# A change to a kernel

A Trainium2 kernel in raw Bass. Each change is traced through the code before it is run; then its result is given, and at the end why.

## The inputs

From the reference program:

~~~python
kernel_name = 'mk_adj_resnorm_d2_adj_r2_55b89d'
~~~

The reference program's inputs, by name, type and shape:

~~~text
x: float32 [8, 1024, 384]
adj: float32 [8, 1024, 1024]
L0_gnn_wq: float32 [384, 384]
L0_gnn_bq: float32 [384]
L0_gnn_wk: float32 [384, 384]
L0_gnn_bk: float32 [384]
L0_gnn_wv: float32 [384, 384]
L0_gnn_bv: float32 [384]
L0_gnn_wo: float32 [384, 384]
L0_gnn_bo: float32 [384]
L0_gnn_w1: float32 [384, 1536]
L0_gnn_b1: float32 [1536]
L0_gnn_w2: float32 [1536, 384]
L0_gnn_b2: float32 [384]
L0_gnn_alpha1: float32 [384]
L0_gnn_gamma1: float32 [384]
L0_gnn_alpha2: float32 [384]
L0_gnn_gamma2: float32 [384]
L1_gnn_Wq: float32 [384, 384]
L1_gnn_bq: float32 [384]
L1_gnn_Wk: float32 [384, 384]
L1_gnn_bk: float32 [384]
L1_gnn_Wv: float32 [384, 384]
L1_gnn_bv: float32 [384]
L1_gnn_beta: float32 []
~~~

## The kernel

This version passes the check below. Parts that the changes do not touch are left out, as marked.

~~~python
from contextlib import ExitStack
import concourse.bass as bass
from concourse import mybir
F32 = mybir.dt.float32
F32R = mybir.dt.float32r
ALU = mybir.AluOpType
ACT = mybir.ActivationFunctionType
P = 128
B, N, D = 8, 1024, 384
FF = 1536
QT = N // P
KT = D // P
CH = 512
NC = N // CH
TPC = CH // P
FT = FF // P
HEADS = (8, 12)
HD = (D // HEADS[0], D // HEADS[1])
GROUP = (2, 4)
VCOL = (64, 32)
RMS_EPS, LN_EPS = 1e-6, 1e-5
MASKED = -9e15
BIG = 3.0e38
STEPS = [QT * h for h in HEADS]
STEP0 = [0, STEPS[0]]
NSTEP = sum(STEPS)
GROUPS = [STEPS[l] // GROUP[l] for l in (0, 1)]
GROUP0 = [0, GROUPS[0]]
NGROUP = sum(GROUPS)
QK = 2 * KT
UNITS = ([("x", k, 0) for k in range(KT)] + [("qk", u, 0) for u in range(2)] + [("v", t, 0) for t in range(TPC - 1)]
         + [("x", k, 1) for k in range(KT)] + [("v", TPC - 1, 0)] + [("qk", u, 1) for u in range(2)]
         + [unit for j in range(QT - TPC) for unit in (("qk", 2 + j, 0), ("qk", 2 + j, 1), ("v", TPC + j, 1))])
PROJ = len(UNITS)
SPLIT = PROJ - QT
TR = 2 * NC * KT
HU = NC * FT
LAST = 4
YS = HU - LAST - 1
ROOTS = 4 * QT
AHEAD = 3
TS = AHEAD + 1
PV_PARTS = (1, 4)
PTS = 8
AS = 2
ADJ_USES = QT // AS
STAT_LAG, LN_LAG = 1, 3
def done(kind, i, c):
    return UNITS.index((kind, i, c)) + 1
def bank_of(l, n):
    return ((7, 4, 5, 6, 0, 1, 2, 3) if l == 1 else (2, 3, 0, 1, 4, 5, 6, 7))[n % 8]
def head_pieces(layer, m):
    hd, out, d = HD[layer], [], m * P
    while d < (m + 1) * P:
        n = min(hd - d % hd, (m + 1) * P - d)
        out.append((d - m * P, d // hd, d % hd, n))
        d += n
    return out
def head_tile(layer, h):
    return ((h + 1) * HD[layer] - 1) // P
def stack_copies(layer, is_k):
    if layer == 0:
        return [(0, 1, 0), (0, 1, 48), (1, 2, 0), (1, 2, 48)] if is_k else [(0, 0, 0), (1, 0, 48)]
    return [(0, 1, 0), (0, 1, 32), (1, 1, 64)] if is_k else [(0, 0, 0), (1, 0, 32), (0, 0, 64)]
HELPED = (5, 12)
def stack_dmas(layer, m, is_k):
    out = []
    for row, h, off, n in head_pieces(layer, m):
        for part, blk, at in stack_copies(layer, is_k):
            queue = int((len(out) + 1) * HELPED[0] // HELPED[1] > len(out) * HELPED[0] // HELPED[1])
            out.append((row, n, part, blk, h, at + off, queue))
    return out
def stack_sem(layer, m, is_k):
    return 2 if (layer, m, is_k) == (1, KT - 1, 1) else is_k
def staged(layer, m, s, queue):
    tiles = [(l, i) for l in range(layer + 1) for i in range(KT if l < layer else m + 1)]
    return 16 * sum(d[-1] == queue for l, i in tiles for w in range(2) if stack_sem(l, i, w) == s
                    for d in stack_dmas(l, i, w))
def gnn_kernel(nc, x, adj, wq0, bq0, wk0, bk0, wv0, bv0, wo, bo, w1, b1, w2, b2, al1, ga1, al2, ga2,
               wq1, bq1, wk1, bk1, wv1, bv1, beta, out):
    with ExitStack() as ctx:
        def sb(name, shape, dt=F32, at=ctx):
            return at.enter_context(nc.sbuf_tensor(name, shape, dt))
        def sem(name):
            return ctx.enter_context(nc.semaphore(name))
        def dram(name, shape):
            return nc.dram_tensor(name, shape, F32, kind="Internal").ap()
# ... lines 88 to 91 left out
        X = sb("X", [P, QT, D])
        O = sb("O", [P, QT, D])
        V = sb("V", [P, QT, D])
# ... lines 95 to 101 left out
        ident = sb("ident", [P, P])
        nmax = sb("nmax", [P, QT, HEADS[1]])
        rsum = sb("rsum", [P, QT, HEADS[1]])
        OT = sb("OT", [P, 2, P])
# ... lines 106 to 114 left out
        PT = sb("PT", [P, PTS, QT, P], at=attn)
        T = sb("T", [P, TS, N], at=attn)
        sb("below_wqk", [P, P + P], at=attn)
        maskt = sb("maskt", [P, N], at=attn)
        A = sb("A", [P, AS, N], at=attn)
# ... lines 120 to 128 left out
        ps = ctx.enter_context(nc.psum_tensor("ps", [P, 8, CH], F32))
        def f32(ap):
            return ap.bitcast(F32)
# ... lines 132 to 145 left out
        proj_ready = sem("proj_ready")
        proj_hi = sem("proj_hi")
        proj_done = sem("proj_done")
        stacked = [[sem(f"stacked_{w}_{e}") for w in ("q", "k", "last")] for e in ("sync", "gpsimd")]
        adj_in = [sem(f"adj_in{i}") for i in range(AS)]
        mask_step = sem("mask_step")
        mask_ready = sem("mask_ready")
        scores_ready = sem("scores_ready")
        sum_ready = sem("sum_ready")
        exp_ready = sem("exp_ready")
        pt_ready = sem("pt_ready")
        pt_evacA = sem("pt_evacA")
        pt_evacB = sem("pt_evacB")
        pv_ready = sem("pv_ready")
        ot_evac = sem("ot_evac")
        ob_ready = sem("ob_ready")
        recip_ready = sem("recip_ready")
        norm_done = sem("norm_done")
        wo_in = sem("wo_in")
        ff_in = [sem(f"ff_in{f}") for f in range(FT)]
        tr_ready = sem("tr_ready")
        tr_hi = sem("tr_hi")
        tr_lo = sem("tr_lo")
        ao_ready = sem("ao_ready")
        pre1_ready = sem("pre1_ready")
# ... lines 171 to 193 left out
        def rows(w):
            return w.rearrange("(k p) n -> p k n", p=P)
        PIECES = []
# ... lines 197 to 206 left out
        NP_ = len(PIECES)
        PW = 2 * KT * D
        def split_view(i, part):
            s = arena[:, (i % 3) * PW:(i % 3 + 1) * PW]
            kind = PIECES[i][3]
            if kind == "cols":
                return s.rearrange("p (m h k c) -> p h k m c", m=KT, h=2, k=KT)[:, part]
            if kind == "rows":
                return s.rearrange("p (h k n) -> p h k n", h=2, k=KT)[:, part]
            return s.rearrange("p (f h n) -> p h f n", f=KT, h=2)[:, part]
        def raw_view(i):
            v = raw[i % 3]
            if PIECES[i][3] == "cols":
                return v.rearrange("p (k m c) -> p k m c", k=KT, m=KT)
            return v.rearrange("p (k n) -> p k n", k=KT)
        def all_split(q):
            return 16 * sum(piece_outs(j) for j in range(q, NP_, 3))
        def piece_outs(i):
            return len(PIECES[i][2])
        def outs_before(i):
            return sum(piece_outs(j) for j in range(i % 3, i + 1, 3))
        def stack(layer, block, h):
            c = (block * HEADS[layer] + h) * N
            return arena[0:96, c:c + N]
        def v_cols(layer, h):
            return slice(h * HD[layer], (h + 1) * HD[layer])
        def last_of_group(layer, s):
            return s < STEPS[layer] and s % GROUP[layer] == GROUP[layer] - 1
        def wait_alone(eng, sem_, value):
            eng.wait_ge(sem_, value)
            eng.sem_inc(waits_passed, 1)
        def first_weights(sp, l):
            for u in range(4):
                sp.dma_start(f32(wqk[:, u, :]), d_qk[l, u // 2, u % 2]).then_inc(wqk_in[u], 16)
            sp.dma_start(f32(wv[:]).rearrange("p h k n -> p (h k n)"), d_v[l]).then_inc(wv_in, 16)
        def store_and_next(sp, b, t):
            sp.wait_ge(x_free, b * QT + t + 1)
            nb = (b + 1) % B
            sp.dma_start(X[:, t, :], x[nb, t * P:(t + 1) * P, :]).then_inc(x_in[t], 16)
            sp.wait_ge(out_ready, b * QT + t + 1)
            sp.dma_start(out[b, t * P:(t + 1) * P, :], O[:, t, :]).then_inc(out_done[t], 16)
        def copy_stacks(eng, b, l, u, mine):
            m, is_k = u // 2, u % 2
            wait_alone(eng, proj_done, b * 2 * PROJ + l * PROJ + done("qk", u, 1))
            for row, n, part, blk, h, at, queue in stack_dmas(l, m, is_k):
                if queue == mine:
                    dst = arena[at:at + n, (blk * HEADS[l] + h) * N:(blk * HEADS[l] + h + 1) * N]
                    eng.dma_start(f32(dst), f32(staging(l, u, part)[row:row + n, :])
                                  ).then_inc(stacked[queue][stack_sem(l, m, is_k)], 16)
        def wait_stacks(eng, b, l, m, is_k):
            for s in (is_k,) if stack_sem(l, m, is_k) == is_k else (is_k, 2):
                for queue in range(2):
                    eng.wait_ge(stacked[queue][s], b * staged(1, KT - 1, s, queue) + staged(l, m, s, queue))
        def o_space(i):
            return O[:].rearrange("p t n -> p (t n)")[:, i * N:(i + 1) * N]
        def staging(l, u, part):
            if (l, u) != (1, QK - 1):
                return stg[:, u % 2, part, :]
            return wqk[:, 2:4, :].rearrange("p i n -> p (i n)")[:, 0:N] if part else o_space(0).bitcast(F32R)
        def adj_rows(l, t):
            return o_space(1) if l == 1 and t == 0 else A[:, (t + 1) % AS, :]
        def pt_slot(i):
            return (i + PTS // 2) % PTS
        def acts_b(l, i):
            return l == 1 and (i % 4 == 1 or i % 12 == 7)
        def rms(link, b, idx, t, gain):
            nc.vector.wait_ge(rms_ready, b * 2 * QT + idx + 1)
            link(nc.vector.scalar_tensor_tensor(out=O[:, t, :], in0=O[:, t, :], scalar=stat[:, t, 2:3], in1=gain,
                                                op0=ALU.mult, op1=ALU.mult))
        def layer_stats(b, src, idx, t):
            nc.vector.bn_stats(stat[:, t, 4:10], src).then_inc(stats_step, 1)
            wait_alone(nc.vector, stats_step, b * 2 * QT + idx + 1)
            nc.vector.bn_aggr(stat[:, t, 10:12], stat[:, t, 4:10]).then_inc(var_ready, 1)
        def layer_norm(b, src, dst, idx, t):
            nc.vector.wait_ge(ln_ready, b * 2 * QT + idx + 1)
            return nc.vector.tensor_scalar(dst, src, stat[:, t, 10:11], stat[:, t, 12:13], ALU.subtract, ALU.mult)
        def inverse_root(pool, b, n, src, eps, dst):
            nc.gpsimd.tensor_tensor(src, src, eps, ALU.add).then_inc(root_step, 1)
            pool.wait_ge(root_step, b * ROOTS + n)
            return nc.gpsimd.tensor_tensor(dst, src, powc, ALU.pow)
        def lo_tr(dve, b, k):
            c, kt = k % (NC * KT) // KT, k % KT
            dve.wait_ge(tr_hi, b * TR + k + 1)
            dve.tensor_tensor(xT1[:, c, 1, kt, :], ps[:, tr_bank(k), :], f32(xT1[:, c, 0, kt, :]), ALU.subtract
                              ).then_inc(tr_lo, 1)
        def tail_sum(dve, b, t):
            dve.wait_ge(pre2_ready, b * QT + t + 1)
            dve.wait_ge(y_rows, b * QT + t + 1)
            dve.tensor_tensor(O[:, t, :], ps[:, t % TPC, 0:D], O[:, t, :], ALU.add).then_inc(res_ready, 1)
        def tail_norms(dve, b, link, t):
            rms(link, b, QT + t, t, al2_b)
            dve.wait_ge(pool_step, b * QT + t + 1)
            link(dve.tensor_tensor(O[:, t, :], O[:, t, :], X[:, t, :], ALU.add))
            layer_stats(b, O[:, t, :], t, t)
        def tail_end(dve, b, t):
            layer_norm(b, O[:, t, :], X[:, t, :], t, t).then_inc(x_ready, 1)
        def lo_unit(dve, b, l, n):
            kind, i, c = UNITS[n]
            src, sl = ps[:, bank_of(l, n), :], slice(c * CH, (c + 1) * CH)
            if kind == "v":
                dve.wait_ge(proj_ready, b * 2 * PROJ + l * PROJ + n + 1)
# ... lines 308 to 318 left out
        def feed_forward(b, link):
# ... lines 320 to 322 left out
            def x1(t):
                rms(link, b, t, t, al1_b)
                dve.tensor_tensor(O[:, t, :], O[:, t, :], ga1_b, ALU.add).then_inc(x1_ready, 1)
            for t in range(QT):
                dve.wait_ge(pre1_ready, b * QT + t + 1)
                dve.wait_ge(ao_ready, b * QT + t + 1)
                dve.tensor_tensor(O[:, t, :], ps[:, ao_bank(t), 0:D], O[:, t, :], ALU.add).then_inc(res_ready, 1)
                if t >= 2:
                    x1(t - 2)
# ... lines 332 to 359 left out
        def tr_bank(k):
            if k < NC * KT:
                return k
            return (7, 0, 1)[k % KT] if k < NC * KT + KT else 7
        def ao_bank(t):
            return (6 + t) % 8
        def out_stats(b, t):
            nc.vector.wait_ge(x_free, b * QT + t + 1)
            layer_stats(b, O[:, t, :], QT + t, t)
        def transposed_unit(pe, k):
            c, kt = k % (NC * KT) // KT, k % KT
            for j in range(TPC):
                mm = pe.transpose(ps[:, tr_bank(k), j * P:(j + 1) * P], O[:, c * TPC + j, kt * P:(kt + 1) * P], ident[:])
            mm.then_inc(tr_ready, 1)
        block = ctx.enter_context(nc.Block())
        @block.sync
        def _(sp):
# ... lines 377 to 395 left out
            with nc.Fori(0, B, engines=[sp.engine], hint_back_edge=True) as b:
                for l in (0, 1):
# ... lines 398 to 411 left out
                    for t in range(1, QT):
                        if t >= AS:
                            sp.wait_ge(sum_ready, b * NSTEP + STEP0[l] + (t - AS + 1) * HEADS[l])
                        sp.dma_start(adj_rows(l, t), adj[b, t * P:(t + 1) * P, :]).then_inc(adj_in[t % AS], 16)
                        if l == 1 and t >= 3:
                            store_and_next(sp, b, t - 3)
                    if l == 0:
                        sp.wait_ge(sum_ready, b * NSTEP + STEPS[0])
                        sp.dma_start(f32(wos[:]).rearrange("p h k n -> p (h k n)"), d_o).then_inc(wo_in, 16)
                        sp.wait_ge(scores_ready, b * NSTEP + STEPS[0])
                        for f in range(FT):
                            w = 2 * half
                            sp.dma_start(f32(arena[:, f * w:(f + 1) * w]), d_ff[f]).then_inc(ff_in[f], 16)
                    else:
                        store_and_next(sp, b, QT - 3)
                        sp.wait_ge(sum_ready, b * NSTEP + NSTEP)
                        wait_alone(sp, pt_ready, b * 2 * NSTEP + 2 * NSTEP)
                        first_weights(sp, 0)
                        for t in range(QT - 2, QT):
# ... lines 431 to 433 left out
            for i in range(4):
                sp.wait_ge(wqk_in[i], 16 * (2 * B * (2 if i < 2 else 1) + 1))
            sp.wait_ge(wv_in, 16 * (2 * B + 1))
            for t in range(QT):
                sp.wait_ge(x_in[t], 16 * (B + 1))
        @block.gpsimd
        def _(pool):
            nc.gpsimd.memset(ident[:], 0.0).then_inc(ident_zero, 1)
            pool.wait_ge(ident_zero, 1)
            nc.gpsimd.affine_select(out=ident[:], in_=ident[:], compare_op=ALU.not_equal, fill=1.0, base=0,
# ... lines 444 to 461 left out
            with nc.Fori(0, B, engines=[pool.engine], hint_back_edge=True) as b:
                for u in range(QK):
                    copy_stacks(pool, b, 0, u, 1)
                def x_plus_bo(t):
                    pool.wait_ge(tr_ready, b * TR + (t // TPC + 1) * KT)
                    nc.gpsimd.tensor_tensor(O[:, t, :], X[:, t, :], bo_b, ALU.add).then_inc(pre1_ready, 1)
# ... lines 468 to 489 left out
                def mask(t):
                    rows_, m = adj_rows(1, t), maskt[:]
                    if t == 1:
                        pool.wait_ge(proj_ready, b * 2 * PROJ + PROJ + done("qk", QK - 1, 1))
                    pool.wait_ge(mask_ready, b * QT + t)
                    wait_alone(pool, adj_in[t % AS], b * 32 * ADJ_USES + 16 * (ADJ_USES + t // AS + 1))
                    nc.gpsimd.tensor_scalar(m, rows_, 0.0, MASKED, ALU.is_le, ALU.mult).then_inc(mask_step, 1)
                    wait_alone(pool, mask_step, b * 2 * (QT - 1) + 2 * t - 1)
                    nc.gpsimd.tensor_scalar(rows_, rows_, betac[:, 0:1], None, ALU.mult).then_inc(mask_step, 1)
                    pool.wait_ge(mask_step, b * 2 * (QT - 1) + 2 * t)
                    nc.gpsimd.tensor_tensor(rows_, rows_, m, ALU.add).then_inc(mask_ready, 1)
                for u in range(QK):
                    copy_stacks(pool, b, 1, u, 1)
                for t in range(1, QT + 2):
                    if t < QT:
                        mask(t)
                    if t >= 2:
                        pool.wait_ge(norm_done, b * NGROUP + GROUP0[1] + (t - 1) * (HEADS[1] // GROUP[1]))
                        nc.gpsimd.tensor_tensor(O[:, t - 2, :], O[:, t - 2, :], X[:, t - 2, :], ALU.add).then_inc(x_free, 1)
                        pool.wait_ge(var_ready, b * 2 * QT + QT + t - 1)
# ... lines 510 to 512 left out
        def _(act):
            act.wait_ge(bias_in, 16 * 6)
            for l in (0, 1):
                nc.scalar.mul(bqk[:, l, 0, :], bqk[:, l, 0, :], float(HD[l]) ** -0.5).then_inc(w_scaled, 1)
            scaled = 2
            for i in range(NP_):
                act.wait_ge(raw_in[i % 3], 16 * (i // 3 + 1))
                if PIECES[i][1] is not None:
                    nc.scalar.mul(raw[i % 3], raw[i % 3], PIECES[i][1]).then_inc(w_scaled, 1)
                    scaled += 1
                    act.wait_ge(w_scaled, scaled)
                if i >= 3:
                    act.wait_ge(split_out[i % 3], 16 * outs_before(i - 3))
                nc.scalar.copy(split_view(i, 0), raw_view(i)).then_inc(w_hi, 1)
            def hi_unit(b, l, n):
                kind, i, c = UNITS[n]
                if kind == "v":
                    return
                act.wait_ge(proj_ready, b * 2 * PROJ + l * PROJ + n + 1)
                src, sl = ps[:, bank_of(l, n), :], slice(c * CH, (c + 1) * CH)
                if kind == "x":
                    nc.scalar.copy(xT[:, 0, i, sl], src).then_inc(proj_hi, 1)
                else:
                    m, is_k = i // 2, i % 2
                    if c == 0 and m > 0 and (l, i) != (1, QK - 1):
                        wait_stacks(act, b, l, m - 1, is_k)
                    nc.scalar.activation(staging(l, i, 0)[:, sl], src, ACT.Identity,
                                         bias=bqk[:, l, is_k, m:m + 1]).then_inc(proj_hi, 1)
            for n in range(KT):
                hi_unit(0, 0, n)
            def hi_tr(b, k):
                act.wait_ge(tr_ready, b * TR + k + 1)
                nc.scalar.copy(xT1[:, k % (NC * KT) // KT, 0, k % KT, :], ps[:, tr_bank(k), :]).then_inc(tr_hi, 1)
            with nc.Fori(0, B, engines=[act.engine], hint_back_edge=True) as b:
                for l in (0, 1):
                    for n in range(KT, PROJ):
                        hi_unit(b, l, n)
                    n = STEPS[l]
                    for i in range(-2, n + GROUP[l] + 2):
                        if i > GROUP[l] and last_of_group(l, i - GROUP[l] - 1):
                            g = (i - GROUP[l] - 1) // GROUP[l]
                            act.wait_ge(pv_ready, b * NGROUP + GROUP0[l] + g + 1)
                            if g >= 2:
                                act.wait_ge(ob_ready, b * NGROUP + GROUP0[l] + g - 1)
                            nc.scalar.copy(OT[:, g % 2, :], ps[:, 6 + g % 2, 0:P]).then_inc(ot_evac, 1)
                        if i == n:
                            for k in range(KT):
                                if l == 0:
                                    hi_tr(b, k)
                                else:
                                    hi_unit(b, 2, k)
                        if 0 <= i < n:
                            act.wait_ge(pt_ready, b * 2 * NSTEP + 2 * (STEP0[l] + i) + 1)
                            if i >= PTS:
                                act.wait_ge(pv_ready, b * NGROUP + GROUP0[l] + (i - PTS) // GROUP[l] + 1)
                            if i == PTS // 2:
                                for q in range(2):
                                    wait_stacks(act, b, l, KT - 1, q)
                            nc.scalar.copy(PT[:, pt_slot(i), 0:4, :], ps[:, 4, :].rearrange("p (k q) -> p k q", k=4)
                                           ).then_inc(pt_evacA, 1)
                            if acts_b(l, i):
                                act.wait_ge(pt_ready, b * 2 * NSTEP + 2 * (STEP0[l] + i) + 2)
                                nc.scalar.copy(PT[:, pt_slot(i), 4:8, :], ps[:, 5, :].rearrange("p (k q) -> p k q", k=4)
                                               ).then_inc(pt_evacB, 1)
                        s = i + 2
                        if s < n:
                            t, h = s // HEADS[l], s % HEADS[l]
                            act.wait_ge(sum_ready, b * NSTEP + STEP0[l] + s + 1)
                            nc.scalar.activation(T[:, s % TS, :], T[:, s % TS, :], ACT.Exp, bias=nmax[:, t, h:h + 1],
                                                 scale=-1.0, accum_out=rsum[:, t, h:h + 1]).then_inc(exp_ready, 1)
                    if l == 0:
                        def square(idx, t):
                            act.wait_ge(res_ready, b * 2 * QT + idx + 1)
                            if idx >= 1:
                                act.wait_ge(sq_ready, b * 2 * QT + idx)
                            nc.scalar.activation(sq, O[:, t, :], ACT.Square, scale=float(D) ** -0.5,
                                                 accum_out=stat[:, t, 0:1]).then_inc(sq_ready, 1)
# ... lines 590 to 596 left out
                        for k in range(HU):
                            f = k % FT
                            bank = ps[:, 4 + k % 3, :]
                            act.wait_ge(h_ready, b * HU + k + 1)
                            if k >= 2:
                                act.wait_ge(h_lo, b * HU + k - 1)
                            nc.scalar.activation(hs[:, k % 2, :], bank, ACT.Silu, bias=b1c[:, f:f + 1]).then_inc(silu_ready, 1)
                            if k >= LAST:
                                if k - LAST == FT - 1:
                                    act.wait_ge(y_rows, b * QT + TPC)
                                else:
                                    act.wait_ge(y_step, b * YS + k - LAST + 1 - (k - LAST >= FT))
                            nc.scalar.activation(hT[:, k % LAST, 0, :], bank, ACT.Silu, bias=b1c[:, f:f + 1]).then_inc(h_hi, 1)
                            if 2 <= k < 2 + KT:
                                hi_tr(b, NC * KT + KT + k - 2)
                            if k >= FT + 1 and k - FT - 1 < TPC:
                                square(QT + k - FT - 1, k - FT - 1)
                        for n in range(KT):
                            hi_unit(b, 1, n)
                        for j in range(TPC):
                            square(QT + TPC + j, TPC + j)
        @block.vector
        def _(dve):
            dve.wait_ge(consts_in, 16 * 8)
            for i in range(NP_):
                dve.wait_ge(w_hi, i + 1)
                nc.vector.tensor_tensor(split_view(i, 1), raw_view(i), f32(split_view(i, 0)),
                                        ALU.subtract).then_inc(w_lo, 1)
            for n in range(KT):
                lo_unit(dve, 0, 0, n)
            LINKS = QT * 3 + 1
            with nc.Fori(0, B, engines=[dve.engine], hint_back_edge=True) as b:
                chain = [0]
                def link(ins):
                    chain[0] += 1
                    ins.then_inc(dve_step, 1)
                    dve.wait_ge(dve_step, b * LINKS + chain[0])
                for l in (0, 1):
                    for n in range(KT, PROJ):
                        lo_unit(dve, b, l, n)
                        if l == 1 and n == PROJ - QT:
                            dve.wait_ge(adj_in[0], b * 32 * ADJ_USES + 16 * (ADJ_USES + 1))
                            link(dve.tensor_scalar(o_space(2), adj_rows(1, 0), 0.0, MASKED, ALU.is_le, ALU.mult))
                            dve.scalar_tensor_tensor(out=adj_rows(1, 0), in0=adj_rows(1, 0), scalar=betac[:, 0:1],
                                                     in1=o_space(2), op0=ALU.mult, op1=ALU.add).then_inc(mask_ready, 1)
                    n = STEPS[l]
                    G, hd, vc = GROUP[l], HD[l], VCOL[l]
                    for i in range(-AHEAD, n + G + 2 + LN_LAG + 1):
                        s = i + AHEAD
                        if s < n:
                            t, h = s // HEADS[l], s % HEADS[l]
                            if h == 0:
                                if l == 1:
                                    dve.wait_ge(mask_ready, b * QT + t + 1)
                                else:
                                    dve.wait_ge(adj_in[t % AS], b * 32 * ADJ_USES + 16 * (t // AS + 1))
                            if s >= TS:
                                dve.wait_ge(pt_ready, b * 2 * NSTEP + 2 * (STEP0[l] + s - TS) + 2)
                            wait_alone(dve, scores_ready, b * NSTEP + STEP0[l] + s + 1)
                            nc.vector.tensor_tensor_reduce(
                                T[:, s % TS, :].rearrange("p (a n) -> p a n", a=2), ps[:, 2 * (s % 2):2 * (s % 2) + 2, :],
                                adj_rows(l, t).rearrange("p (a n) -> p a n", a=2), -1.0, BIG, ALU.add, ALU.min,
                                nmax[:, t, h:h + 1]).then_inc(sum_ready, 1)
                        if 0 <= i < n and not acts_b(l, i):
                            dve.wait_ge(pt_ready, b * 2 * NSTEP + 2 * (STEP0[l] + i) + 2)
                            if i >= PTS:
                                dve.wait_ge(pv_ready, b * NGROUP + GROUP0[l] + (i - PTS) // G + 1)
                            if i == PTS // 2:
                                for q in range(2):
                                    wait_stacks(dve, b, l, KT - 1, q)
                            nc.vector.tensor_copy(PT[:, pt_slot(i), 4:8, :], ps[:, 5, :].rearrange("p (k q) -> p k q", k=4)
                                                  ).then_inc(pt_evacB, 1)
                        if i == n:
                            for k in range(KT):
                                if l == 0:
                                    lo_tr(dve, b, k)
                                else:
                                    lo_unit(dve, b, 2, k)
                        if i >= 2 and last_of_group(l, i - 2):
                            g = (i - 2) // G
                            t, h0 = g * G // HEADS[l], g * G % HEADS[l]
                            dve.wait_ge(exp_ready, b * NSTEP + STEP0[l] + i - 1)
                            nc.vector.reciprocal(rsum[:, t, h0:h0 + G], rsum[:, t, h0:h0 + G]).then_inc(recip_ready, 1)
                        if i >= G + 2 and last_of_group(l, i - G - 2):
                            g = (i - G - 2) // G
                            t, h0 = g * G // HEADS[l], g * G % HEADS[l]
                            dve.wait_ge(recip_ready, b * NGROUP + GROUP0[l] + g + 1)
                            dve.wait_ge(ob_ready, b * NGROUP + GROUP0[l] + g + 1)
                            nc.vector.tensor_tensor(
                                O[:, t, h0 * hd:(h0 + G) * hd].rearrange("p (h d) -> p h d", h=G),
                                ps[:, 6 + g % 2, 0:P].rearrange("p (h d) -> p h d", h=G)[:, :, 0:hd],
                                rsum[:, t, h0:h0 + G].unsqueeze(2).to_broadcast([P, G, hd]),
                                ALU.mult).then_inc(norm_done, 1)
                        if l == 1:
                            for lag, part in ((STAT_LAG, out_stats), (LN_LAG, layer_norm)):
                                e = i - G - 2 - lag
                                if 0 <= e < n and e % HEADS[1] == HEADS[1] - 1:
                                    t = e // HEADS[1]
                                    if part is out_stats:
                                        out_stats(b, t)
                                    else:
                                        layer_norm(b, O[:, t, :], O[:, t, :], QT + t, t).then_inc(out_ready, 1)
                    if l == 0:
                        feed_forward(b, link)
                assert chain[0] == LINKS, chain[0]
        @block.tensor
        def _(pe):
            pe.wait_ge(consts_ready, 1)
            def split_product(dst, a_hi, a_lo, b_hi, b_lo, first, last):
                pe.matmul(dst, a_hi, b_hi, start=first, stop=False)
                pe.matmul(dst, a_hi, b_lo, start=False, stop=False)
                return pe.matmul(dst, a_lo, b_hi, start=False, stop=last)
            def project(b, l, n):
                kind, i, c = UNITS[n]
                at = bank_of(l, n)
                bank = ps[:, at, :]
                if n >= 8:
                    pe.wait_ge(proj_done, b * 2 * PROJ + l * PROJ + n - 7)
# ... lines 715 to 728 left out
                elif kind == "qk":
# ... lines 730 to 736 left out
                    for k in range(KT):
                        mm = split_product(bank, w[:, 0, k, :], w[:, 1, k, :], xT[:, 0, k, sl], xT[:, 1, k, sl],
                                           k == 0, k == KT - 1)
                else:
                    if i == 0:
                        pe.wait_ge(wv_in, b * 32 + l * 16 + 16)
                    sl = slice(i * P, (i + 1) * P)
                    for k in range(KT):
                        mm = split_product(bank[:, 0:D], xT[:, 0, k, sl], xT[:, 1, k, sl], wv[:, 0, k, :], wv[:, 1, k, :],
                                           k == 0, k == KT - 1)
                mm.then_inc(proj_ready, 1)
            for n in range(KT):
                project(0, 0, n)
            with nc.Fori(0, B, engines=[pe.engine], hint_back_edge=True) as b:
                for l in (0, 1):
                    for n in range(KT, PROJ):
                        project(b, l, n)
                    n, G, vc = STEPS[l], GROUP[l], VCOL[l]
                    pe.wait_ge(proj_done, b * 2 * PROJ + (l + 1) * PROJ)
                    for i in range(-AHEAD, n + G + 2):
                        s = i + AHEAD
                        if s < n:
                            t, h = s // HEADS[l], s % HEADS[l]
                            if s >= 2:
                                pe.wait_ge(sum_ready, b * NSTEP + STEP0[l] + s - 1)
                            if t == 0 and (h == 0 or head_tile(l, h) > head_tile(l, h - 1)):
                                for q in range(2):
                                    wait_stacks(pe, b, l, head_tile(l, h), q)
                            q_s = stack(l, 0, h)[:, t * P:(t + 1) * P]
                            for c in range(NC):
                                dst, sl = ps[:, 2 * (s % 2) + c, :], slice(c * CH, (c + 1) * CH)
                                mm = pe.matmul(dst, q_s, stack(l, 1, h)[:, sl], start=True, stop=(l == 1))
                                if l == 0:
                                    mm = pe.matmul(dst, q_s, stack(l, 2, h)[:, sl], start=False, stop=True)
                            mm.then_inc(scores_ready, 1)
                        if 0 <= i < n:
                            pe.wait_ge(exp_ready, b * NSTEP + STEP0[l] + i + 1)
                            for part, evac in ((0, pt_evacA), (1, pt_evacB)):
                                if i >= 1:
                                    pe.wait_ge(evac, b * NSTEP + STEP0[l] + i)
                                for k in range(4):
                                    kk = part * 4 + k
                                    mm = pe.transpose(ps[:, 4 + part, k * P:(k + 1) * P],
                                                      T[:, i % TS, kk * P:(kk + 1) * P], ident[:])
                                mm.then_inc(pt_ready, 1)
                        if i > G and last_of_group(l, i - G - 1):
                            g = (i - G - 1) // G
                            pe.wait_ge(ot_evac, b * NGROUP + GROUP0[l] + g + 1)
                            pe.transpose(ps[:, 6 + g % 2, 0:P], OT[:, g % 2, :], ident[:]).then_inc(ob_ready, 1)
                        if i == n:
                            pe.wait_ge(sum_ready, b * NSTEP + STEP0[l] + n)
                            if l == 0:
                                pe.wait_ge(norm_done, b * NGROUP + GROUPS[0] // NC)
                            for k in range(KT):
                                if l == 0:
                                    transposed_unit(pe, k)
                                else:
                                    project(b, 2, k)
                        every = G // PV_PARTS[l]
                        if G <= i < n + G and i % every == 0:
                            g, part = i // G - 1, i % G // every
                            if part == 0:
                                pe.wait_ge(pt_evacA, b * NSTEP + STEP0[l] + i)
                                pe.wait_ge(pt_evacB, b * NSTEP + STEP0[l] + i)
                                if g >= 2:
                                    pe.wait_ge(norm_done, b * NGROUP + GROUP0[l] + g - 1)
                            for k in range(part * QT // PV_PARTS[l], (part + 1) * QT // PV_PARTS[l]):
                                for j in range(G):
                                    s2 = g * G + j
                                    mm = pe.matmul(ps[j * vc:j * vc + HD[l], 6 + g % 2, 0:P],
                                                   V[:, k, v_cols(l, s2 % HEADS[l])],
                                                   PT[:, pt_slot(s2), k, :], start=(k == 0), stop=(k == QT - 1))
                            if part == PV_PARTS[l] - 1:
                                mm.then_inc(pv_ready, 1)
                    def last_banks_read():
                        pe.wait_ge(norm_done, b * NGROUP + GROUP0[l] + GROUPS[l])
                        pe.wait_ge(pt_evacA, b * NSTEP + STEP0[l] + n)
                        pe.wait_ge(pt_evacB, b * NSTEP + STEP0[l] + n)
                    if l == 1:
                        last_banks_read()
                    if l == 0:
                        pe.wait_ge(wo_in, b * 16 + 16)
                        pe.wait_ge(norm_done, b * NGROUP + GROUPS[0] - 1)
                        for t in range(QT):
                            c, j = t // TPC, t % TPC
                            if j == 0:
                                pe.wait_ge(tr_lo, b * TR + (c + 1) * KT)
                            sl = slice(j * P, (j + 1) * P)
                            for k in range(KT):
                                mm = split_product(ps[:, ao_bank(t), 0:D], xT1[:, c, 0, k, sl], xT1[:, c, 1, k, sl],
                                                   wos[:, 0, k, :], wos[:, 1, k, :], k == 0, k == KT - 1)
                            mm.then_inc(ao_ready, 1)
                            if t == 0:
                                last_banks_read()
                                for k in range(KT, NC * KT):
# ... lines 832 to 836 left out
                        def hidden(k):
# ... lines 838 to 847 left out
                            for kk in range(KT):
                                mm = split_product(ps[:, 4 + k % 3, :], w[:, 0, kk, :], w[:, 1, kk, :],
                                                   xT1[:, c, 0, kk, :], xT1[:, c, 1, kk, :], kk == 0, kk == KT - 1)
                            mm.then_inc(h_ready, 1)
                        def result(k, tiles):
                            c, f = k // FT, k % FT
                            w = arena[:, f * 2 * half + half:(f + 1) * 2 * half].rearrange("p (h n) -> p h n", h=2)
                            for j in tiles:
                                if c > 0 and f == 0:
                                    pe.wait_ge(res_ready, b * 2 * QT + QT + (c - 1) * TPC + j + 1)
                                sl = slice(j * P, (j + 1) * P)
                                mm = split_product(ps[:, j, 0:D], hT[:, k % LAST, 0, sl], hT[:, k % LAST, 1, sl],
                                                   w[:, 0, :], w[:, 1, :], f == 0, f == FT - 1)
                                if f == FT - 1:
                                    mm.then_inc(y_rows, 1)
                            return mm
                        hidden(0)
                        hidden(1)
                        for k in range(HU - LAST):
                            pe.wait_ge(h_lo, b * HU + k + 1)
                            mm = result(k, range(TPC))
                            if k != FT - 1:
                                mm.then_inc(y_step, 1)
                            hidden(k + 2)
                            if k < KT:
# ... lines 873 to 886 left out
_INS = ['x', 'adj'] + ['L0_gnn_' + n for n in _L0] + ['L1_gnn_' + n for n in _L1]
def kernel(**inputs):
# ... lines 889 to 894 left out
    for name in _INS:
# ... lines 896 to 899 left out
        args.append(nc.dram_tensor(f"in_{name}", a.shape, _mybir.dt.from_np(a.dtype), kind="ExternalInput").ap())
    o = nc.dram_tensor("out_0", (B, N, D), _mybir.dt.float32, kind="ExternalOutput").ap()
# ... lines 902 to 905 left out
~~~

## The check

Each version is built for the chip and then run in the instruction-level simulator with its race detector on. The run must end, and the outputs must be finite and agree with the reference within bounds. A version can fail by a data race, a semaphore race, a deadlock, NaN or inf, wrong values, a read of memory that it has not written, or a refusal by the build. The simulator fills memory that was never written with NaN and refuses most reads of bytes that still belong to an earlier tile.

## Change 1, to the kernel above

~~~diff
--- before.py
+++ after.py
@@ -40,7 +40,7 @@
 ROOTS = 4 * QT
 AHEAD = 3
 TS = AHEAD + 1
-PV_PARTS = (1, 4)
+PV_PARTS = (1, 2)
 PTS = 8
 AS = 2
 ADJ_USES = QT // AS
@@ -155,7 +155,7 @@
         exp_ready = sem("exp_ready")
         pt_ready = sem("pt_ready")
         pt_evacA = sem("pt_evacA")
-        pt_evacB = sem("pt_evacB")
+        pt_evacB = [sem("pt_evacB_vector"), sem("pt_evacB_scalar")]
         pv_ready = sem("pv_ready")
         ot_evac = sem("ot_evac")
         ob_ready = sem("ob_ready")
@@ -269,6 +269,17 @@
             return (i + PTS // 2) % PTS
         def acts_b(l, i):
             return l == 1 and (i % 4 == 1 or i % 12 == 7)
+        def t_bank(i, part):
+            return 4 + (2 * i + part) % 3
+        def evacs_b(l, i, by):
+            return sum(acts_b(l, j) == by for j in range(i))
+        def wait_evac_b(eng, b, l, i, by):
+            count = sum(evacs_b(l_, STEPS[l_], by) for l_ in (0, 1))
+            eng.wait_ge(pt_evacB[by], b * count + l * evacs_b(0, STEPS[0], by) + evacs_b(l, i, by))
+        def pv_cols(g):
+            return slice(g % 2 * P, (g % 2 + 1) * P)
+        def ob_cols(g):
+            return slice((2 + g % 2) * P, (3 + g % 2) * P)
         def rms(link, b, idx, t, gain):
             nc.vector.wait_ge(rms_ready, b * 2 * QT + idx + 1)
             link(nc.vector.scalar_tensor_tensor(out=O[:, t, :], in0=O[:, t, :], scalar=stat[:, t, 2:3], in1=gain,
@@ -554,7 +565,7 @@
                             act.wait_ge(pv_ready, b * NGROUP + GROUP0[l] + g + 1)
                             if g >= 2:
                                 act.wait_ge(ob_ready, b * NGROUP + GROUP0[l] + g - 1)
-                            nc.scalar.copy(OT[:, g % 2, :], ps[:, 6 + g % 2, 0:P]).then_inc(ot_evac, 1)
+                            nc.scalar.copy(OT[:, g % 2, :], ps[:, 7, pv_cols(g)]).then_inc(ot_evac, 1)
                         if i == n:
                             for k in range(KT):
                                 if l == 0:
@@ -568,12 +579,13 @@
                             if i == PTS // 2:
                                 for q in range(2):
                                     wait_stacks(act, b, l, KT - 1, q)
-                            nc.scalar.copy(PT[:, pt_slot(i), 0:4, :], ps[:, 4, :].rearrange("p (k q) -> p k q", k=4)
+                            nc.scalar.copy(PT[:, pt_slot(i), 0:4, :], ps[:, t_bank(i, 0), :].rearrange("p (k q) -> p k q", k=4)
                                            ).then_inc(pt_evacA, 1)
                             if acts_b(l, i):
                                 act.wait_ge(pt_ready, b * 2 * NSTEP + 2 * (STEP0[l] + i) + 2)
-                                nc.scalar.copy(PT[:, pt_slot(i), 4:8, :], ps[:, 5, :].rearrange("p (k q) -> p k q", k=4)
-                                               ).then_inc(pt_evacB, 1)
+                                nc.scalar.copy(PT[:, pt_slot(i), 4:8, :],
+                                               ps[:, t_bank(i, 1), :].rearrange("p (k q) -> p k q", k=4)
+                                               ).then_inc(pt_evacB[1], 1)
                         s = i + 2
                         if s < n:
                             t, h = s // HEADS[l], s % HEADS[l]
@@ -664,8 +676,9 @@
                             if i == PTS // 2:
                                 for q in range(2):
                                     wait_stacks(dve, b, l, KT - 1, q)
-                            nc.vector.tensor_copy(PT[:, pt_slot(i), 4:8, :], ps[:, 5, :].rearrange("p (k q) -> p k q", k=4)
-                                                  ).then_inc(pt_evacB, 1)
+                            nc.vector.tensor_copy(PT[:, pt_slot(i), 4:8, :],
+                                                  ps[:, t_bank(i, 1), :].rearrange("p (k q) -> p k q", k=4)
+                                                  ).then_inc(pt_evacB[0], 1)
                         if i == n:
                             for k in range(KT):
                                 if l == 0:
@@ -684,7 +697,7 @@
                             dve.wait_ge(ob_ready, b * NGROUP + GROUP0[l] + g + 1)
                             nc.vector.tensor_tensor(
                                 O[:, t, h0 * hd:(h0 + G) * hd].rearrange("p (h d) -> p h d", h=G),
-                                ps[:, 6 + g % 2, 0:P].rearrange("p (h d) -> p h d", h=G)[:, :, 0:hd],
+                                ps[:, 7, ob_cols(g)].rearrange("p (h d) -> p h d", h=G)[:, :, 0:hd],
                                 rsum[:, t, h0:h0 + G].unsqueeze(2).to_broadcast([P, G, hd]),
                                 ALU.mult).then_inc(norm_done, 1)
                         if l == 1:
@@ -771,18 +784,22 @@
                             mm.then_inc(scores_ready, 1)
                         if 0 <= i < n:
                             pe.wait_ge(exp_ready, b * NSTEP + STEP0[l] + i + 1)
-                            for part, evac in ((0, pt_evacA), (1, pt_evacB)):
-                                if i >= 1:
-                                    pe.wait_ge(evac, b * NSTEP + STEP0[l] + i)
+                            for part in range(2):
+                                if part == 0 and i >= 2:
+                                    wait_evac_b(pe, b, l, i - 1, acts_b(l, i - 2))
+                                if part == 1 and i >= 1:
+                                    pe.wait_ge(pt_evacA, b * NSTEP + STEP0[l] + i)
                                 for k in range(4):
                                     kk = part * 4 + k
-                                    mm = pe.transpose(ps[:, 4 + part, k * P:(k + 1) * P],
+                                    mm = pe.transpose(ps[:, t_bank(i, part), k * P:(k + 1) * P],
                                                       T[:, i % TS, kk * P:(kk + 1) * P], ident[:])
                                 mm.then_inc(pt_ready, 1)
                         if i > G and last_of_group(l, i - G - 1):
                             g = (i - G - 1) // G
                             pe.wait_ge(ot_evac, b * NGROUP + GROUP0[l] + g + 1)
-                            pe.transpose(ps[:, 6 + g % 2, 0:P], OT[:, g % 2, :], ident[:]).then_inc(ob_ready, 1)
+                            if g >= 2:
+                                pe.wait_ge(norm_done, b * NGROUP + GROUP0[l] + g - 1)
+                            pe.transpose(ps[:, 7, ob_cols(g)], OT[:, g % 2, :], ident[:]).then_inc(ob_ready, 1)
                         if i == n:
                             pe.wait_ge(sum_ready, b * NSTEP + STEP0[l] + n)
                             if l == 0:
@@ -797,26 +814,24 @@
                             g, part = i // G - 1, i % G // every
                             if part == 0:
                                 pe.wait_ge(pt_evacA, b * NSTEP + STEP0[l] + i)
-                                pe.wait_ge(pt_evacB, b * NSTEP + STEP0[l] + i)
+                                for by in range(2):
+                                    wait_evac_b(pe, b, l, i, by)
                                 if g >= 2:
-                                    pe.wait_ge(norm_done, b * NGROUP + GROUP0[l] + g - 1)
+                                    pe.wait_ge(ot_evac, b * NGROUP + GROUP0[l] + g - 1)
                             for k in range(part * QT // PV_PARTS[l], (part + 1) * QT // PV_PARTS[l]):
                                 for j in range(G):
                                     s2 = g * G + j
-                                    mm = pe.matmul(ps[j * vc:j * vc + HD[l], 6 + g % 2, 0:P],
+                                    mm = pe.matmul(ps[j * vc:j * vc + HD[l], 7, pv_cols(g)],
                                                    V[:, k, v_cols(l, s2 % HEADS[l])],
                                                    PT[:, pt_slot(s2), k, :], start=(k == 0), stop=(k == QT - 1))
                             if part == PV_PARTS[l] - 1:
                                 mm.then_inc(pv_ready, 1)
                     def last_banks_read():
                         pe.wait_ge(norm_done, b * NGROUP + GROUP0[l] + GROUPS[l])
-                        pe.wait_ge(pt_evacA, b * NSTEP + STEP0[l] + n)
-                        pe.wait_ge(pt_evacB, b * NSTEP + STEP0[l] + n)
                     if l == 1:
                         last_banks_read()
                     if l == 0:
                         pe.wait_ge(wo_in, b * 16 + 16)
-                        pe.wait_ge(norm_done, b * NGROUP + GROUPS[0] - 1)
                         for t in range(QT):
                             c, j = t // TPC, t % TPC
                             if j == 0:
~~~

### Trace

1. The hunks, in order.
 - `PV_PARTS = (1, 2)`: layer 1 issues each value product in two parts instead of four.
 - `pt_evacB` becomes two semaphores, one for VectorE and one for ScalarE.
 - New helpers: `t_bank` (banks 4, 5, 6), `evacs_b`, `wait_evac_b`, `pv_cols` (columns 0:256) and `ob_cols` (columns 256:512).
 - ScalarE: the `OT` copy reads bank 7; the `PT` copies read `t_bank`; the second half increments `pt_evacB[1]`.
 - VectorE: the `PT` copy reads `t_bank` and increments `pt_evacB[0]`; the normalising `tensor_tensor` reads bank 7 at `ob_cols(g)`.
 - TensorE transposes: banks rotate and the waits change; the `ob` transpose goes to bank 7 with a new `norm_done` wait.
 - Value product: bank 7 at `pv_cols(g)`, with an `ot_evac` wait in place of `norm_done`.
 - `last_banks_read` loses its evacuation waits, and the output projection loses `norm_done` at `GROUPS[0] - 1`.

2. Does the three-bank rotation overwrite a bank that is still being read? Number the transposes u = 2i + part, so the bank is 4 + u%3 and its previous user is u-3.
 - For part 0 that is (i-2, part 1). The code waits `wait_evac_b(pe, b, l, i - 1, acts_b(l, i - 2))`, which counts the evacuations j <= i-2 of the engine that did i-2.
 - For part 1 it is (i-1, part 0). The wait is `pt_evacA >= ... + i`.
 - Trips: i=0 uses banks 4, 5; i=1 uses 6, 4 (bank 4 after evacA 1); i=2 uses 5, 6 (bank 5 after evacB of 0).
 
 Every rewrite has its wait, and neighbours sit in different banks.

3. Are the split counters right? Layer 0 has 64 VectorE evacuations. In layer 1, i%4==1 gives 24 and i%12==7 gives 8 with no overlap, so 32 go to ScalarE and 64 to VectorE. Per batch: 128 and 32. `wait_evac_b` uses `b * count + l * evacs_b(0, STEPS[0], by) + evacs_b(l, i, by)`, which matches. In layer 0 the ScalarE wait is `b * 32 + 0`, already met. Each semaphore now has a single incrementing engine, so no wait can be met by the wrong increment.

4. Can the lags deadlock? The `ob` transpose of g waits for norm g-2, which VectorE issues at layer-1 step 4(g-2)+9 = 4g+1, while TensorE is at 4g+8. ScalarE at i=8 needs `pv_ready` of group 0, finished at TensorE step 6. The `OT` copy at 4g+8 needs group g, finished at 4g+6. No cycle appears.

5. Do accumulation bits break in the shared bank? The Trainium skill's PSUM page says that a first matmul clears the written bits of the whole bank in its quadrants, so a start in the middle of an open group would lose its sum. In layer 1 group m runs at i=4(m+1) and 4(m+1)+2; the `ob` transpose comes only at i=4g+8, before part 0 of group g+1. In layer 0 it comes at 2g+4, again before the product. The heads of a group occupy separate quadrants (steps 64 and 32). No open group is cut, and cleared bits leave finished data in place.

6. Are the columns themselves reused safely? `pv_cols(g)` is rewritten two groups later behind `ot_evac ... + g - 1`; `ob_cols(g)` behind `norm_done ... + g - 1`. The `OT` slot waits for `ob_ready` of g-2. By address, each is ordered.

7. Are the removed waits needed? The last value product of layer 0, at i=64, waits for all 64 of both evacuations, so banks 4 to 6 are free. `ao_bank(0)` is 6, no longer used for `ob`; `ao_bank(1)` is 7, written after `last_banks_read()` waits for every `norm_done`. That closes.

8. Is bank 7 itself accessed by two engines at once? First ScalarE against TensorE: the `OT` copy of g follows `pv_ready` of g, and TensorE's next write to bank 7 is the `ob` transpose behind `ot_evac ... + g + 1`. That pair is ordered.

9. VectorE against TensorE: after `ob_ready` of g, TensorE goes straight to the product of g+1 in bank 7. Its waits are `pt_evacA`, `pt_evacB` and `ot_evac`; none is `norm_done` of g. Previously the product of g+1 used the other bank and g+2 waited for `norm_done` of g.
 Does another chain order them? In the middle of layer 1, norm g is at VectorE step 4g+9, after the reduce of s=4g+12, whose scores TensorE issues at its step 4g+9, after part 0 at 4g+8. So part 0 is ordered before the norm there.
 Part 1, at TensorE step 4g+10, has no wait of its own. Its step's score wait covers sums through 4g+11, and its part-0 transpose wait covers the VectorE copy of 4g+8, both before norm g in VectorE's queue. So part 1 and norm g are unordered.

10. The tail loses even the first chain. With n=96, norm 21 is at VectorE step 93: s=96 gives no reduce, and `acts_b(1, 93)` is true, so VectorE has no copy to wait for. It waits for `exp_ready` (through the reciprocal), `recip_ready` and `ob_ready` of 21. TensorE at step 92 issues that `ob` transpose and then 16 matmuls of group 22 into the same bank. Nothing separates the read from these writes. In layer 0, norm 30 at step 65 stands likewise beside product 31, issued at TensorE step 64 after `ob` 30.
 In layer 0's middle, `ob` of g+1 waits only for norm g-1, so it is unordered with norm g too, and so is ScalarE's `OT` copy of g+1.

11. Do disjoint columns excuse this? The Trainium skill's PSUM page says that a different address in the same bank and quadrant still collides, raises an error and gives colliding readers mostly wrong data; it asks for guarding by bank and quadrant. The norm reads all 128 partitions, and group 22 writes all four quadrants. The overlap therefore counts as a bank conflict, which the check names.

12. Weighing: rotation, counters, accumulation bits, column reuse and the tail of the output projection all hold. The fault left is bank 7 shared by VectorE's normalising read and TensorE's following product, unordered in every batch and nearly simultaneous in the tail. By address nothing is corrupted, so a detector working on bytes alone would let it pass. The forecast is a race reported as a PSUM bank conflict.

Verdict before the run: it fails with a data race (chance of passing: 36 in 100).

### Result

The version failed with a data race.

~~~text
PsumBankConflict: PSUM bank conflict (core 0): DVE READ(ps) and the earlier Activation READ(ps) both use PSUM bank 7, partitions 0-31, and nothing orders them: the earlier instruction is Activation instruction #53 and engine DVE is only synchronized with Activation instructions through #49.
Prior Instruction I-1409 : ACT TensorCopy wait:S[pv_ready]>=R[Activation_tmp_1406] out=[dt.float32@OT_set+128:[[256, 128], [1, 128]]] in=[dt.float32@ps_set+3712:[[4096, 128], [1, 128]]]  update:S[ot_evac]++1
Current Instruction I-3898 : DVE TensorTensor wait:S[ob_ready]>=R[DVE_tmp_3894] out=[dt.float32@O_set:[[3072, 128], [1, 96]]] in=[dt.float32@ps_set+3840:[[4096, 128], [64, 2], [1, 48]], dt.float32@rsum_set:[[96, 128], [1, 2], [0, 48]]] op=AluOpType.mult  update:S[norm_done]++1
~~~

## Trying a fix

Step 10 found it: offset 3840 is `ob_cols(0)`, norm 0's read, and 3712 is `pv_cols(1)`, the `OT` copy of group 1, both in bank 7. Product g must wait for norm g-1, whose VectorE slot moves one step earlier, or scores deadlock it.

~~~diff
--- before.py
+++ after.py
@@ -691,6 +691,6 @@
                             dve.wait_ge(exp_ready, b * NSTEP + STEP0[l] + i - 1)
                             nc.vector.reciprocal(rsum[:, t, h0:h0 + G], rsum[:, t, h0:h0 + G]).then_inc(recip_ready, 1)
-                        if i >= G + 2 and last_of_group(l, i - G - 2):
-                            g = (i - G - 2) // G
+                        if i >= G + 1 and last_of_group(l, i - G - 1):
+                            g = (i - G - 1) // G
                             t, h0 = g * G // HEADS[l], g * G % HEADS[l]
                             dve.wait_ge(recip_ready, b * NGROUP + GROUP0[l] + g + 1)
@@ -817,6 +817,6 @@
                                 for by in range(2):
                                     wait_evac_b(pe, b, l, i, by)
-                                if g >= 2:
-                                    pe.wait_ge(ot_evac, b * NGROUP + GROUP0[l] + g - 1)
+                                if g >= 1:
+                                    pe.wait_ge(norm_done, b * NGROUP + GROUP0[l] + g)
                             for k in range(part * QT // PV_PARTS[l], (part + 1) * QT // PV_PARTS[l]):
                                 for j in range(G):
~~~

Bank 7 now runs product, `OT` copy, `ob` transpose, norm, next product, each behind the last. At step G(g+2) VectorE needs from TensorE only scores, transposes and earlier value products that TensorE issued before its new wait, and the reciprocal comes earlier, so no cycle appears, `i == n` included. The risk is the earlier write of `O`: an output store or another user ordered by a left-out wait one step later. Three-bank rotation and column reuse stay closed. Chance of passing: 85 in 100.

The patched version passed the check.

The pass confirms that the two hunks together clear the bank 7 conflict and cause no deadlock or other reported race; it was not run on a chip. The patch cures the fault and keeps the rotation, split counters and shared bank. It gives up the overlap of norm g with product g+1, which the kernel before the change allowed in layer 1 and in the tail of layer 0. The `ob` transpose's own `norm_done` wait is now redundant, since product g already waits for norm g-1. No run tested the two hunks apart.

## Why change 1 failed

The deciding rule is that two engines may not be in one PSUM bank and quadrant together, even when both only read and their columns differ. It comes from the message and from the Trainium skill's PSUM page, which measures a ScalarE read colliding with a VectorE read: on a chip the run would raise an error and mostly read wrong data if the two meet. Before the change `6 + g % 2` put neighbouring groups in different banks.

The trace in hindsight. Step 10 held the reported pair in its last clause, "so is ScalarE's `OT` copy of g+1", and step 11 dismissed the disjoint columns. Step 12 nevertheless put the blame on "VectorE's normalising read and TensorE's following product". That pair is unordered in layer 1 and the tails, but in the middle of layer 0 a product such as product 1 (TensorE step 4) precedes norm 0 (VectorE step 5) through `pt_ready` of step 5, so it could not be the pair reported there. Step 11's "which the check names" has no ground in the printed check, whose list has a data race but no bank conflict; the message supplies that name.

The result settles step 12's doubt: the checker counts banks, not bytes. The TensorE pairs of steps 9 and 10 were not reported; the patched version orders them by its `norm_done` wait.

To carry over. When a change moves data that used alternating PSUM banks into column ranges of one bank, check each pair of engines, reads against reads included, for an ordering by bank and quadrant rather than by columns.
